# A change to a kernel

A Trainium2 kernel in raw Bass. Each change is traced through the code before it is run; then its result is given, and at the end why.

## The inputs

From the reference program:

~~~python
kernel_name = 'mk_xattn_ffn_d2_seqx_r8_5e05f7'
~~~

The reference program's inputs, by name, type and shape:

~~~text
x: float32 [128, 64, 128]
ctx_1024: float32 [128, 64, 128]
mask_BxS2_bf0: bool [128, 64]
L0_xattn_Wq: float32 [128, 128]
L0_xattn_bq: float32 [128]
L0_xattn_Wk: float32 [128, 128]
L0_xattn_bk: float32 [128]
L0_xattn_Wv: float32 [128, 128]
L0_xattn_bv: float32 [128]
L0_xattn_Wo: float32 [128, 128]
L0_xattn_bo: float32 [128]
L0_ffn_norm_scale: float32 [128]
L0_ffn_gate_w: float32 [32, 128]
L0_ffn_gate_b: float32 [32]
L0_ffn_w1: float32 [32, 256, 128]
L0_ffn_b1: float32 [32, 256]
L0_ffn_w2: float32 [32, 128, 128]
L0_ffn_b2: float32 [32, 128]
L1_xattn_Wq: float32 [128, 128]
L1_xattn_bq: float32 [128]
L1_xattn_Wk: float32 [128, 128]
L1_xattn_bk: float32 [128]
L1_xattn_Wv: float32 [128, 128]
L1_xattn_bv: float32 [128]
L1_xattn_Wo: float32 [128, 128]
L1_xattn_bo: float32 [128]
L1_ffn_gate_w: float32 [8, 128]
L1_ffn_w1: float32 [8, 352, 128]
L1_ffn_w3: float32 [8, 352, 128]
L1_ffn_w2: float32 [8, 128, 352]
~~~

## The kernel

This version passes the check below. Parts that the changes do not touch are left out, as marked.

~~~python
from contextlib import ExitStack
from functools import partial
import concourse.bass as bass
from concourse import mybir
F32 = mybir.dt.float32
BF16 = mybir.dt.bfloat16
F16 = mybir.dt.float16
I32 = mybir.dt.int32
U32 = mybir.dt.uint32
U8 = mybir.dt.uint8
ALU = mybir.AluOpType
ACT = mybir.ActivationFunctionType
AX = mybir.AxisListType
P = 128
B, S, D = 128, 64, 128
# ... lines 16 to 18 left out
TILES = TOKENS // P
ITERS = TILES // 2
# ... lines 21 to 42 left out
class Step:
# ... lines 44 to 49 left out
    def at(self, k):
        return Step(self.m, self.c + k, self.base)
    def first(self, k):
        return isinstance(self.g, int) and self.g < k
# ... lines 54 to 59 left out
    def at(self, k):
        return Quad(self.m4, self.c + k, self.base)
def hold(eng, sem, value):
    eng.wait_ge(sem, value)
    eng.nop(nofuse=True)
def build(nc, a, out, ts, ys, bias_parts):
    with ExitStack() as ctx:
# ... lines 67 to 70 left out
        bank = [ctx.enter_context(nc.psum_tensor(f"bank{i}", [P, 512], F32)) for i in range(8)]
        X = sb("X", [P, TILES, D])
# ... lines 73 to 88 left out
        before = sb("before", [P, P], BF16)
# ... lines 90 to 199 left out
                for k in range(K0):
                    nc.vector.memset(flags[:, k:k + 1], float((K0 - k) * FLAG))
                    nc.vector.scalar_tensor_tensor(rank_of[:, k * P:(k + 1) * P], ident[:], float((K0 - k) * FLAG),
                                                   before_f, ALU.mult, ALU.add)
            def output_bias(pe):
                pe.wait_ge(const_in, 32)
                pe.wait_ge(wm_in, 16)
                for q in range(2):
                    last = nc.tensor.matmul(bank[0][:, q * D:(q + 1) * D], bias_t[:, 6 + q:7 + q].broadcast_to([P, P]),
                                            Wm[:, 4 * q + 3, :], start=True, stop=True)
                last.then_inc(bv_wo, 1)
            def clear_values(pool):
                for q in range(2):
                    nc.gpsimd.memset(Vp[q][:], 0.0).then_inc(setup_pool, 1)
            return {f.__name__: f for f in (load_constants, load_experts, store_bias_parts, load_weights, fill, convert,
                                            output_bias, clear_values)}
        x_rows = a["x"].rearrange("b s d -> (b s) d").rearrange("(i p) d -> p i d", p=P)
        ctx_rows = a["ctx_1024"].rearrange("b s d -> (b s) d").rearrange("(i p) d -> p i d", p=P)
        ts_rows = ts.rearrange("(i p) d -> p i d", p=P)
        ys_rows = ys.rearrange("(g c p) d -> g p c d", c=GROUP, p=P)
        x_in = [sem(f"x_in{q}") for q in range(2)]
        ctx_in = [sem(f"ctx_in{q}") for q in range(2)]
        t_stored = [sem(f"t_stored{q}") for q in range(2)]
        gathered = [sem(f"gathered{q}") for q in range(2)]
        weights_out = sem("weights_out")
# ... lines 225 to 231 stand in the diff
            place[0] = 0
            ctx_t = carve2(2 * D)
            xn = carve2(2 * D)
            CX = carve2(4 * D)
            QKs = carve2(4 * D)
            Qt, Kt = [v[:, 0:2 * D] for v in QKs], [v[:, 2 * D:4 * D] for v in QKs]
            QKe, QKr = (carve(4 * D), carve(4 * D)) if layer else (None, None)
            Kbd, Qbd = carve2(1024), carve2(1024)
            Mk = None if layer else carve2(2 * S, BF16)
            mxT = carve(2 * P)
            Pt = [carve(512) for _ in range(UNITS)]
            rec = carve(2 * D)
            aoT = carve2(2 * D)
            t = carve2(2 * D)
            tT = carve2(2 * D)
            lg, tp, ta = carve2(2 * (E1 if layer else E0)), carve2(16), carve2(16, U32)
            small = {n: carve2(w) for n, w in (("st_a", 12), ("mv_a", 4), ("ve_a", 2), ("rs_a", 2), ("mm_a", 2), ("st_r", 12),
                                               ("mv_r", 4), ("ve_r", 4), ("rs_r", 4), ("nm", 2), ("nm_a", 2), ("mm", 4),
# ... lines 250 to 256 stand in the diff
            gw = gate_w[:, E0:E0 + E1] if layer else gate_w[:, 0:E0]
            U_, O_, R_, M_, P_ = bank[0:4], bank[4], bank[5], bank[6], bank[7]
            base = layer * ITERS
            def tiles(buf, i):
                return buf[:, bass.ds(i.n * 2, 2), :]
            constants = None if layer else setup()
            def bodies(eng, body, rest=None):
                at = lambda n: body(Step(0, n, base), lambda k: 0 <= n + k < ITERS)
                for n in range(-4, 4):
                    at(n)
                    if n == -1 and rest:
                        rest(eng)
# ... lines 269 to 275 stand in the diff
                def _(sp):
                    def load(i):
                        q = i.par
                        if not i.first(2):
                            sp.wait_ge(s["cx_psum"], i.g - 1)
                        if not layer:
                            sp.dma_start(tiles(X, i), x_rows[:, bass.ds(i.n * 2, 2), :]).then_inc(x_in[q], 16)
                        sp.dma_start(ctx_t[q].rearrange("p (i d) -> p i d", i=2),
                                     ctx_rows[:, bass.ds(i.n * 2, 2), :]).then_inc(ctx_in[q], 16)
                    def store(i):
                        sp.wait_ge(s["t_ready"], i.g + 1)
                        sp.dma_start(ts_rows[:, bass.ds(i.n * 2, 2), 0:D],
                                     t[i.par].rearrange("p (i d) -> p i d", i=2)).then_inc(t_stored[i.par], 16)
                    for n in range(STORE_LAG):
                        load(Step(0, n, base))
                        if not layer and n == 0:
                            constants["load_constants"](sp)
                        if not layer and n >= 2:
                            constants["load_experts"](sp, n - 2)
                    if not layer:
                        constants["store_bias_parts"](sp)
                    if layer:
                        sp.dma_start(W1a, a["w13_1"]).then_inc(expert_in, 16)
                        sp.dma_start(W1b, a["w2_1"]).then_inc(expert_in, 16)
                    with sp.Fori(STORE_LAG // 2, ITERS // 2) as m:
# ... lines 301 to 303 left out
                    for n in range(ITERS - STORE_LAG, ITERS):
                        store(Step(0, n, base))
                    for q in range(2):
                        sp.wait_ge(t_stored[q], 16 * (ITERS + base) // 2)
# ... lines 308 to 312 left out
                def _(pool):
# ... lines 314 to 322 left out
                    def scale_inputs(i):
                        ve, rs = small["ve_a"][i.par], small["rs_a"][i.par]
                        if not layer:
                            hold(pool, s["moments_a"], i.g + 1)
                            nc.gpsimd.tensor_scalar(ve, small["mv_a"][i.par].rearrange("p (i c) -> p i c", i=2)[:, :, 1],
# ... lines 328 to 330 left out
                        if layer:
                            pool.wait_ge(s["neg_a"], i.n + 1)
                            pool.wait_ge(s["rstd_a"], i.g + 1)
                            pool.nop(nofuse=True)
                            nc.gpsimd.tensor_tensor(small["mm_a"][i.par], rs, small["nm_a"][i.par], ALU.mult
                                                    ).then_inc(s["mean_a"], 1)
                    def spread(i, dst, src, done):
                        nc.gpsimd.tensor_tensor(
                            dst[i.par].rearrange("p (b j k) -> p b j k", b=4, j=4),
                            src[i.par].rearrange("p (b k) -> p b k", b=4).unsqueeze(2).broadcast_to([P, 4, 4, S]),
                            head_of[:].unsqueeze(1).unsqueeze(3).broadcast_to([P, 4, 4, S]),
                            ALU.mult).then_inc(s[done], 1)
                    def scale_outputs(i):
                        q = i.par
                        ve, rs, nm = small["ve_r"][q], small["rs_r"][q], small["nm"][q]
                        moments = small["mv_r"][q].rearrange("p (i c) -> p i c", i=2)
                        mean, var = moments[:, :, 0], moments[:, :, 1]
                        w = 2 if layer else 4
                        if not layer:
                            hold(pool, s["moments_r"], i.g + 1)
                            nc.gpsimd.tensor_scalar(ve[:, 2:4], var, 1.0 + EPS, EPS * EPS, ALU.mult, ALU.add)
                            nc.gpsimd.tensor_scalar(ve[:, 0:2], var, EPS, None, ALU.add).then_inc(s["pool_r"], 1)
                            nc.gpsimd.tensor_scalar(nm, mean, -1.0, None, ALU.mult).then_inc(s["mean_r"], 1)
                        pool.wait_ge(s["pool_r"], i.g + 1)
                        nc.gpsimd.tensor_tensor(rs[:, 0:w], ve[:, 0:w], power[:, 0:w], ALU.pow).then_inc(s["mean_r"], 1)
                        if layer:
                            pool.wait_ge(s["neg_r"], i.n + 1)
                        pool.wait_ge(s["mean_r"], i.n + 1 + 2 * ITERS if layer else i.n * 2 + 2)
                        last = nc.gpsimd.tensor_tensor(
                            small["mm"][q][:, 0:w].rearrange("p (c i) -> p c i", i=2),
                            rs[:, 0:w].rearrange("p (c i) -> p c i", i=2),
                            nm.unsqueeze(1).broadcast_to([P, w // 2, 2]), ALU.mult)
                        if not layer:
                            last = nc.gpsimd.tensor_scalar(small["rs1"][q], rs[:, 0:2], 1.0, None, ALU.add)
                        last.then_inc(s["rstd_r"], 1)
                    def keep_top(i):
                        hold(pool, s["chosen"], i.g + 1)
                        nc.gpsimd.tensor_copy(tiles(top, i), tp[i.par].rearrange("p (i e) -> p i e", i=2))
# ... lines 369 to 376 stand in the diff
                        if on(1):
                            if not nx.first(2):
                                pool.wait_ge(s["t_psum"], (nx.g - 1) * UNITS)
                            if isinstance(nx.n, int) and nx.n == 0:
                                pool.wait_ge(setup_dve, 1)
                                pool.wait_ge(const_in, 32)
                            pool.nop(nofuse=True)
                            nc.gpsimd.tensor_copy(Mk[nx.par].rearrange("p (i s) -> p i s", i=2),
                                                  tiles(mask_rows, nx)).then_inc(s["mask_here"], 1)
                            pool.wait_ge(s["keys"], nx.n + 1)
# ... lines 387 to 394 stand in the diff
                        if on(-2):
                            scale_outputs(i.at(-2))
                        if on(5):
                            gather(i.at(5), 1)
                        if on(3):
                            scale_inputs(i.at(3))
                        if on(5):
                            gather(i.at(5), 2)
                        if on(-4):
                            keep_top(i.at(-4))
                        if on(5):
                            gather(i.at(5), 3)
                    if layer:
                        for n in range(-5, ITERS + 4):
                            body_with_gathers(Step(0, n, base), lambda k: 0 <= n + k < ITERS)
                    else:
                        constants["clear_values"](pool)
                        bodies(pool, body)
                @block.vector
                def _(dve):
                    def stats(i, st, mv, stats_sem, moments_sem):
                        q = i.par
                        for j in range(2):
                            nc.vector.bn_stats(st[q][:, 6 * j:6 * j + 6],
                                               X[:, bass.ds(i.n * 2 + j, 1), :].rearrange("p i d -> p (i d)")
# ... lines 420 to 424 left out
                        if layer:
                            hold(dve, s[moments_sem], i.g + 1)
                            moments = mv[q].rearrange("p (i c) -> p i c", i=2)
                            at_output = mv is small["mv_r"]
                            nc.vector.tensor_scalar(small["nm" if at_output else "nm_a"][q], moments[:, :, 0], -1.0, None,
                                                    ALU.mult).then_inc(s["neg_r" if at_output else "neg_a"], 1)
                            nc.vector.tensor_scalar((small["ve_r"] if mv is small["mv_r"] else small["ve_a"])[q][:, 0:2],
                                                    moments[:, :, 1], EPS, None, ALU.add
                                                    ).then_inc(s["pool_r" if mv is small["mv_r"] else "eps_a"], 1)
                    def combine(i):
                        q = i.par
                        hold(dve, gathered[q], (i.half + 1) * 16 * 2 * K0)
                        nc.vector.tensor_reduce(rows_sum.rearrange("p (i d) -> p i d", i=2),
                                                gb[q].rearrange("p (i k d) -> p i d k", i=2, k=K0), AX.X, ALU.add
                                                ).then_inc(s["row_sum"], 1)
                        hold(dve, s["row_sum"], i.n + 1)
                        nc.vector.tensor_tensor(tiles(X, i), tiles(X, i), rows_sum.rearrange("p (i d) -> p i d", i=2),
                                                ALU.add).then_inc(s["combined"], 1)
                    def offsets(i):
                        q = i.par
                        dve.wait_ge(s["rstd_a"], i.g + 1)
                        for j in range(2):
                            last = nc.vector.tensor_scalar(
                                small["mm_a"][q][:, j:j + 1], small["mv_a"][q][:, 2 * j:2 * j + 1],
                                small["rs_a"][q][:, j:j + 1], -1.0, ALU.mult, ALU.mult)
                        last.then_inc(s["mean_a"], 1)
                    def score_unit(i, r):
                        g4 = i.g * UNITS
                        dve.wait_ge(s["score_psum"], g4 + r + 1)
                        nc.vector.tensor_reduce(mx[:].rearrange("p (w c) -> p w c", w=2)[:, :, 32 * r:32 * r + 4],
                                                U_[r][:, :].rearrange("p (w j k) -> p w j k", w=2, j=4), AX.X, ALU.max
                                                ).then_inc(s["score_max"], 1)
                    def max_rows(i):
                        dve.wait_ge(s["mx_psum"], i.g + 1)
# ... lines 459 to 465 stand in the diff
                            nc.vector.tensor_copy(dst, src).then_inc(s["logits"], 1)
                        else:
                            nc.vector.tensor_tensor(dst, src, gate_b[:].unsqueeze(1).broadcast_to([P, 2, E0]),
                                                    ALU.add).then_inc(s["logits"], 1)
                    def choose(i):
                        q = i.par
                        if not i.first(2):
                            dve.wait_ge(s["top_kept"], i.g - 1)
                        hold(dve, s["logits"], i.g + 1)
                        for j in range(2):
                            nc.vector.max(tp[q][:, 8 * j:8 * j + 8], lg[q][:, j * n_e:(j + 1) * n_e]
                                          ).then_inc(s["top8"], 1)
                        hold(dve, s["top8"], i.g * 2 + 2)
                        for j in range(2):
                            last = nc.vector.max_index(ta[q][:, 8 * j:8 * j + 8], tp[q][:, 8 * j:8 * j + 8],
                                                       lg[q][:, j * n_e:(j + 1) * n_e])
                        last.then_inc(s["chosen"], 1)
                    def divide(i):
                        q = i.par
                        dve.wait_ge(s["o_psum"], i.g + 1)
                        nc.vector.reciprocal(rec, O_[:, 2 * D:4 * D]).then_inc(s["o_recip"], 1)
                        dve.wait_ge(s["o_recip"], i.g + 1)
                        nc.vector.tensor_tensor(aoT[q], O_[:, 0:2 * D], rec, ALU.mult).then_inc(s["o_normed"], 1)
                    def weigh(i, buf, src, b0, b1, tab, done):
                        for h, b in ((0, b0), (1, b1)):
                            at = slice(h * 2 * D, (h + 1) * 2 * D)
                            last = nc.vector.scalar_tensor_tensor(
                                buf[:, at].rearrange("p (b s) -> p b s", s=S),
                                src[:, at].rearrange("p (b s) -> p b s", s=S), b,
                                tab[:].unsqueeze(1).broadcast_to([P, 4, S]), ALU.add, ALU.mult)
                        last.then_inc(s[done], 1)
                    def rotate(i):
                        dve.wait_ge(s["rot_psum"], i.n + 1)
                        weigh(i, QKr, M_, bias_t[:, 4:5], bias_t[:, 5:6], sin, "rot")
                        dve.wait_ge(s["rot"], i.n + 1)
                        nc.vector.tensor_tensor(QKs[i.par], QKe, QKr, ALU.add).then_inc(s["rope"], 1)
                    def add_output(i):
                        hold(dve, s["wo_psum"], i.g + 1)
                        nc.vector.tensor_tensor(tiles(X, i), R_[:, 0:2 * D].rearrange("p (i d) -> p i d", i=2),
                                                tiles(X, i), ALU.add).then_inc(s["added"], 1)
                    def output_stats(i):
# ... lines 507 to 513 stand in the diff
                        if on(0):
                            for r in range(UNITS):
                                score_unit(i, r)
                            max_rows(i)
                        if on(-1):
# ... lines 519 to 532 stand in the diff
                            for r in range(UNITS):
                                score_unit(i, r)
                        if on(-1):
                            divide(pv)
                        if on(1):
                            dve.wait_ge(s["qk_psum"], nx.g + 1)
                            if not (isinstance(nx.n, int) and nx.n < 1):
                                dve.wait_ge(s["rope"], nx.n)
                            weigh(nx, QKe, P_, bq, bk, cos, "qk")
                            rotate(nx)
                        if on(-3):
                            read_logits(p3)
                        if on(3):
                            hold(dve, s["combined"], i.at(3).n + 1)
                            stats(i.at(3), small["st_a"], small["mv_a"], "stats_a", "moments_a")
                        if on(4):
                            combine(i.at(4))
                        if on(-1):
                            add_output(pv)
                        if on(-3):
                            choose(p3)
                        if on(-1):
                            output_stats(pv)
                    if not layer:
                        constants["fill"](dve)
                    bodies(dve, body_with_sums if layer else body, None if layer else constants["convert"])
                @block.scalar
                def _(act):
                    def exps(i, r):
                        act.wait_ge(s["t_psum"], i.g * UNITS + r + 1)
                        nc.scalar.activation(Pt[r], U_[r][:, :], ACT.Exp, scale=SCALE).then_inc(s["probs"], 1)
                    def projections(i):
                        if layer:
                            act.wait_ge(s["rope"], i.n + 1)
                            for dst, src, done in ((Kbd, Kt, "kbd"), (Qbd, Qt, "qbd")):
                                for j in range(4):
                                    last = nc.scalar.activation(
                                        dst[i.par].rearrange("p (b j k) -> p b j k", b=4, j=4)[:, :, j, :],
                                        src[i.par].rearrange("p (b k) -> p b k", b=4), ACT.Copy,
                                        scale=head_of[:, j:j + 1])
                                last.then_inc(s[done], 1)
                        else:
# ... lines 575 to 578 left out
                            nc.scalar.activation(Kt[i.par], P_[:, 2 * D:4 * D], ACT.Identity, bias=bk
                                                 ).then_inc(s["keys"], 1)
                            nc.scalar.activation(Qt[i.par], P_[:, 0:2 * D], ACT.Identity, bias=bq
# ... lines 582 to 584 left out
                        for u in range(2):
                            rows = slice(64 * u, 64 * u + 64)
                            last = nc.scalar.activation(
                                Vp[i.par][rows, :].rearrange("p (g j c) -> p g j c", g=16, j=2)
                                [:, :, :, u * HD:(u + 1) * HD],
                                P_[rows, :].rearrange("p (g j u d) -> p g j u d", g=16, j=2, u=2)[:, :, :, u, :],
                                ACT.Copy)
                        last.then_inc(s["vbd"], 1)
                    def expert_rows(i):
                        q = i.par
                        act.wait_ge(s["rstd_r"], i.g + 1)
                        if not i.first(2):
                            act.wait_ge(t_stored[q], 16 * (i.half + base // 2))
                            act.wait_ge(s["tt_psum"], i.g - 1)
                        act.nop(nofuse=True)
                        mm, rs = small["mm"][q], small["rs_r"][q]
                        c = 0 if layer else 2
                        for j in range(2):
                            last = nc.scalar.activation(
                                t[q][:, j * D:(j + 1) * D],
                                X[:, bass.ds(i.n * 2 + j, 1), :].rearrange("p i d -> p (i d)"), ACT.Identity,
                                bias=mm[:, c + j:c + j + 1], scale=rs[:, c + j:c + j + 1])
                        last.then_inc(s["t_ready"], 1)
                    def add_normalised(i):
                        q = i.par
                        act.wait_ge(s["t_ready"], i.g + 1)
# ... lines 611 to 618 stand in the diff
                        act.nop(nofuse=True)
                        for j in range(2):
                            last = nc.scalar.activation(
                                xn[q][:, j * D:(j + 1) * D],
                                X[:, bass.ds(i.n * 2 + j, 1), :].rearrange("p i d -> p (i d)"), ACT.Identity,
# ... lines 624 to 642 stand in the diff
                        if on(0) and layer:
                            act.wait_ge(s["mx_psum"], i.g + 1)
                            nc.scalar.activation(mxT, R_[:, 0:2 * P], ACT.Copy).then_inc(s["mx_here"], 1)
                        if on(0):
                            for r in range(UNITS):
                                exps(i, r)
                        if on(1) and layer:
                            projections(nx)
                        if on(2) and not layer:
                            normalise(ex)
                    if not layer:
                        constants["load_weights"](act)
                    bodies(act, body)
                @block.tensor
                def _(pe):
                    tiles_rb = [(r, b) for b in range(2) for r in range(UNITS)]
                    def scores(i):
                        if not layer and isinstance(i.n, int) and i.n == 0:
                            pe.wait_ge(setup_dve, 1)
                            pe.wait_ge(bo_split, 1)
                        pe.wait_ge(s["kbd"], i.g + 1)
                        pe.wait_ge(s["rope"] if layer else s["queries"], i.n + 1)
                        if not i.first(1):
                            pe.wait_ge(s["probs"], i.g * UNITS)
                        if not layer:
                            pe.wait_ge(s["mask_here"], i.n + 1)
                        pe.nop(nofuse=True)
# ... lines 670 to 688 left out
                    def maxima(i):
                        pe.wait_ge(s["score_max"], (i.g + 1) * UNITS)
                        for w in range(2):
                            last = nc.tensor.transpose(R_[:, w * P:(w + 1) * P], mx[:, w * P:(w + 1) * P], ident[:])
# ... lines 693 to 721 left out
                    def values(i):
                        pe.wait_ge(s["vbd"], i.g + 1)
                        pe.wait_ge(s["probs"], (i.g + 1) * UNITS)
                        if not i.first(1):
                            pe.wait_ge(s["o_normed"], i.g)
                        pe.nop(nofuse=True)
# ... lines 728 to 756 left out
                                         ).then_inc(done, 1)
                    def next_values(i):
                        pe.wait_ge(s["qk"] if layer else s["queries"], i.n + 1)
                        for b in range(4):
                            for u in range(2):
                                last = nc.tensor.matmul(P_[64 * u:64 * u + 64, b * P:(b + 1) * P],
                                                        CX[i.par][:, b * S:(b + 1) * S], wv, start=True, stop=True)
                        last.then_inc(s["v_psum"], 1)
                    def output(i):
                        pe.wait_ge(s["o_normed"], i.g + 1)
                        if not layer and isinstance(i.n, int) and i.n == 0:
                            pe.wait_ge(bo_split, 11)
                        nc.tensor.matmul(R_[:, 0:2 * D].rearrange("p (w d) -> p w d", w=2), ones_b[:],
                                         bo3[layer][:].unsqueeze(1).broadcast_to([P, 2, D]), start=True, stop=False,
                                         skip_group_check=True)
                        for w in range(2):
                            last = nc.tensor.matmul(R_[:, w * P:(w + 1) * P],
                                                    aoT[i.par][:, w * P:(w + 1) * P], wo, start=False, stop=True,
                                                    skip_group_check=True)
                        last.then_inc(s["wo_psum"], 1)
                    def rows_turned(i):
                        pe.wait_ge(s["t_ready"], i.g + 1)
                        for w in range(2):
                            last = nc.tensor.transpose(M_[:, w * P:(w + 1) * P],
                                                       t[i.par][:, w * P:(w + 1) * P], ident[:])
# ... lines 782 to 798 stand in the diff
                        if on(1):
                            pe.wait_ge(s["cx"], nx.g + 1)
# ... lines 801 to 827 stand in the diff
                            scores(i)
                        if on(-1):
                            values(pv)
                        if on(1):
                            pe.wait_ge(s["cx"], nx.g + 1)
                            if on(0):
                                pe.wait_ge(s["vbd"], i.g + 1)
                            projections(nx, P_, wq, wk, s["qk_psum"])
                        if on(-3):
                            rows_turned(p3)
                        if on(-2):
                            pe.wait_ge(s["added"], pv.g)
                        if on(0):
                            maxima(i)
                            turned(i)
                        if on(1):
                            if on(-3):
# ... lines 845 to 858 stand in the diff
                                pe.wait_ge(s["rot"], nx.n + 1)
                            inputs(ex)
                    if not layer:
                        constants["output_bias"](pe)
                    bodies(pe, body_with_rotation if layer else body)
        chain = sem("chain")
        chained = [0]
        hot = sem("hot")
        ranks = sem("ranks")
        expo = sem("expo")
        at_least = sem("at_least")
        owner = sem("owner")
        slot_iota = sem("slot_iota")
        counted = sem("counted")
        def inverse_iotas(K, NT):
            return carve(NT * K, F16), carve(TILES // 4)
        def slots(layer):
            E, K = (2 * E1, K1) if layer else (E0, K0)
            NT = SLOT_TILES[layer]
            TE = TILES * E
            chunks = TE // 512
            place[0] = 0
            iota_s, ids = inverse_iotas(K, NT)
            oh = carve(TE * K, BF16)
            CT, POS = carve(TE), carve(TE)
# ... lines 884 to 911 left out
            with nc.Block() as block:
# ... lines 913 to 924 left out
                def _(dve):
# ... lines 926 to 940 left out
                    if layer:
                        late = at_b.rearrange("p (c k i r) -> p c k i r", c=chunks, k=K, r=4)
                        assert EARLY // w == chunks - 1
                        link(nc.vector.tensor_scalar(late[:, chunks - 1, :, EARLY % w:, :],
                                                     late[:, chunks - 1, :, EARLY % w:, :], float(E1), None, ALU.add))
# ... lines 946 to 1014 left out
                def _(act):
# ... lines 1016 to 1022 left out
                    if not layer:
                        act.wait_ge(expert_in, 128)
                        flat = W[:, 0:E0 * 256]
                        nc.scalar.activation(flat, flat, ACT.Copy, scale=bias_t[:, 8:9])
# ... lines 1027 to 1050 left out
        def invert(layer):
            K = K1 if layer else K0
# ... lines 1053 to 1064 left out
            with nc.Block() as block:
# ... lines 1066 to 1109 left out
                def _(act):
                    if not layer:
                        nc.scalar.activation(b12_all, ones_f[:].broadcast_to([P, b12_words]), ACT.Copy, scale=0.0
                                             ).then_inc(b_moved, 1)
                    for n in range(PAIRS):
# ... lines 1115 to 1118 left out
                        for j in range(2):
                            at = (2 * n + j) % QUARTER
                            last = nc.scalar.activation(
                                by_id[c].rearrange("p (i k s) -> p i k s", i=2, k=K)[:, j, :, :],
                                hot_low[c].rearrange("p (i s k) -> p i k s", i=2, k=K)[:, j, :, :], ACT.Copy,
                                scale=ids[:, at:at + 1])
# ... lines 1125 to 1143 left out
        e = {n: sem(n) for n in ("xt_psum", "xt", "h_psum", "clipped", "gated", "hidden", "ht_psum", "ht", "y_psum",
# ... lines 1145 to 1162 left out
        def final_add(dve, n, gb, res):
# ... lines 1164 to 1167 left out
            dve.nop(nofuse=True)
            for k in range(K1):
                for j in range(2):
                    xt = X[:, 2 * n + j, :]
                    at = (j * K1 + k) * D
                    src = xt if k == 0 else res[r][:, j * D:(j + 1) * D]
                    last = nc.vector.scalar_tensor_tensor(
                        res[r][:, j * D:(j + 1) * D], gb[q][:, at:at + D],
                        wts[:, 2 * n + j, k:k + 1], src, ALU.mult, ALU.add)
# ... lines 1177 to 1226 left out
        def transposed_rows(i, pe, XE, A_):
            pe.wait_ge(slots_in[i.quad], (i.fourth + i.base // 4 + 1) * 16 * GROUP)
            if not i.first(2):
                pe.wait_ge(e["xt"], i.g - 1)
# ... lines 1231 to 1239 left out
        def experts0():
# ... lines 1241 to 1249 left out
            with nc.Block() as block:
# ... lines 1251 to 1263 left out
                def _(pe):
                    held = [ctx.enter_context(pe.register(f"experts{q}")) for q in range(2)]
                    def hidden(i, half, own):
                        if half == 0:
                            pe.wait_ge(e["xt"], i.g + 1)
                        if not i.first(2):
                            pe.wait_ge(e["clipped"], (i.g - 2) * 2 + half + 1)
                        pe.nop(nofuse=True)
# ... lines 1272 to 1279 left out
                    def body(i, ahead, main, behind):
                        nx, pv = i.at(1), i.at(-1)
# ... lines 1282 to 1286 left out
                        if behind:
                            pe.wait_ge(e["hidden"], pv.g + 1)
                            if not pv.first(1):
                                pe.wait_ge(e["ht"], pv.g)
                            for c in range(GROUP):
                                last = nc.tensor.transpose(C_[:, c * P:(c + 1) * P],
                                                           HA[pv.par][:, c * P:(c + 1) * P], ident[:])
# ... lines 1294 to 1296 left out
                        own_before = digits(word_of(held[pv.par]), E0) if behind else None
                        if ahead:
                            pe.reg_load(held[nx.par], group_experts[0:1, bass.ds(nx.n, 1)])
                        if behind:
                            pe.wait_ge(e["ht"], pv.g + 1)
                            if not pv.first(1):
                                pe.wait_ge(e["y"], pv.g)
                            pe.nop(nofuse=True)
                            for c in range(GROUP):
# ... lines 1306 to 1309 left out
                                last = nc.tensor.matmul(y, AT[pv.par][:, c * P:(c + 1) * P],
# ... lines 1311 to 1315 left out
                def _(act):
                    def body(i, ahead, main, behind):
                        nx, pv = i.at(1), i.at(-1)
                        if ahead:
                            act.wait_ge(e["xt_psum"], nx.g + 1)
                            nc.scalar.activation(XT[nx.par], A_[nx.par][:, :], ACT.Copy).then_inc(e["xt"], 1)
                        if behind:
                            act.wait_ge(e["ht_psum"], pv.g + 1)
                            nc.scalar.activation(AT[pv.par], C_[:, :], ACT.Copy).then_inc(e["ht"], 1)
# ... lines 1325 to 1329 left out
                def _(dve):
                    def row_weights(i):
                        dve.wait_ge(slots_in[i.quad], (i.fourth + 1) * 16 * GROUP)
                        dve.nop(nofuse=True)
# ... lines 1334 to 1343 left out
                    def body(i, ahead, main, behind):
                        nx, pv = i.at(1), i.at(-1)
# ... lines 1346 to 1361 left out
                        if behind:
                            dve.wait_ge(e["y_psum"], pv.g + 1)
                            if not pv.first(2):
                                dve.wait_ge(results_out[pv.par], pv.half * 16)
                            dve.nop(nofuse=True)
                            nc.vector.tensor_tensor(YE[pv.par].rearrange("p (c d) -> p c d", c=GROUP),
                                                    Y_[:, :].rearrange("p (c d) -> p c d", c=GROUP),
                                                    row_w[pv.quad].unsqueeze(2).broadcast_to([P, GROUP, D]), ALU.mult
                                                    ).then_inc(e["y"], 1)
                    pipeline_in_quads(dve, groups, 0, body)
        def experts1():
# ... lines 1373 to 1382 left out
            with nc.Block() as block:
# ... lines 1384 to 1386 left out
                def _(pool):
# ... lines 1388 to 1393 left out
                    pool.nop(nofuse=True)
# ... lines 1395 to 1398 left out
                    pool.nop(nofuse=True)
                    for n in range(EARLY // 2, ITERS):
                        final_gather(pool, n, gb)
                @block.sync
                def _(sp):
# ... lines 1404 to 1411 left out
                    for n in range(overlapped, ITERS):
                        final_store(sp, n, res)
                    for q in range(2):
                        sp.wait_ge(stored[q], 16 * ITERS // 2)
# ... lines 1416 to 1441 left out
                def _(pe):
                    held = [ctx.enter_context(pe.register(f"experts_1_{q}")) for q in range(2)]
                    own = {}
                    def body(i, c, lag1, lag2, main, ahead):
# ... lines 1446 to 1448 left out
                        if main and c == 0:
                            hold(pe, e["xt"], i.g + 1)
# ... lines 1451 to 1460 left out
                        if lag2:
# ... lines 1462 to 1466 left out
                            pe.nop(nofuse=True)
# ... lines 1468 to 1483 left out
                        if ahead:
# ... lines 1485 to 1487 left out
                            pe.wait_ge(e["xt"], nx.g)
# ... lines 1489 to 1494 left out
                def _(act):
                    def body(i, c, lag1, lag2, main, ahead):
# ... lines 1497 to 1507 left out
                        if ahead:
                            nx = i.at(1)
                            act.wait_ge(e["xt_psum"], nx.g + 1)
                            nc.scalar.activation(XT[nx.par], A_[:, :], ACT.Copy).then_inc(e["xt"], 1)
                    tiles_of(act, body)
                @block.vector
                def _(dve):
# ... lines 1515 to 1530 left out
                    for n in range(overlapped, ITERS):
# ... lines 1532 to 1593 left out
~~~

## The check

Each version is built for the chip and then run in the instruction-level simulator with its race detector on. The run must end, and the outputs must be finite and agree with the reference within bounds. A version can fail by a data race, a semaphore race, a deadlock, NaN or inf, wrong values, a read of memory that it has not written, or a refusal by the build. The simulator fills memory that was never written with NaN and refuses most reads of bytes that still belong to an earlier tile. The race detector takes semaphore waits and drains, with what follows from them, as order. Queue order serves between TensorE's matmuls and transposes, except in the row-tile case below; on another engine it does not order a compute instruction's write after an earlier compute instruction's read, whatever the distance. It also counts as data races, when nothing orders them, two engines on one PSUM bank and 32-partition quadrant, reads included; two matmuls from different row tiles of one tiling mode into one bank and quadrant; and two Pool instructions in which different Q7 cores both read or both write the same 16 partitions, the cores being counted from each operand's start partition. A wait on an engine's compute instruction covers its earlier compute instructions. Most reads of SBUF or PSUM bytes last written under another tensor's name are refused, padding included.

## Change 1, to the kernel above

~~~diff
--- before.py
+++ after.py
@@ -225,7 +225,7 @@
         names = ("stats_a", "moments_a", "eps_a", "rstd_a", "normed", "cx_psum", "cx", "v_psum", "vbd", "qk_psum",
                  "qk", "rot_psum", "rot", "keys", "queries", "rope", "kbd", "qbd", "score_psum", "score_max", "mx_psum",
                  "mx_here", "t_psum", "probs", "o_psum", "o_recip", "o_normed", "wo_psum",
-                 "added", "stats_r", "moments_r", "pool_r", "rstd_r", "mean_r", "neg_r", "neg_a", "t_ready", "tt_psum", "tt",
+                 "added", "stats_r", "moments_r", "pool_r", "rstd_r", "mean_r", "neg_r", "neg_a", "rows_added", "t_ready", "tt_psum", "tt",
                  "gate_psum", "logits", "top8", "chosen", "top_kept", "row_sum", "combined", "mask_here", "mean_a")
         s = {n: sem(n) for n in names}
         def attention(layer):
@@ -250,7 +250,6 @@
                                                ("rs1", 2))}
             gb = carve2(2 * K0 * D) if layer else None
             rows_sum = carve(2 * D) if layer else None
-            late = 3 if layer else 2
             wq, wk, wv, wo = (Wm[:, 4 * layer + n, :] for n in range(4))
             bq, bk = bias_t[:, 2 * layer:2 * layer + 1], bias_t[:, 2 * layer + 1:2 * layer + 2]
             n_e = E1 if layer else E0
@@ -269,7 +268,7 @@
                 with eng.Fori(2, (ITERS - 4) // 2) as m:
                     for c in range(2):
                         body(Step(m, c, base), lambda k: True)
-                for n in range(ITERS - 4, ITERS + 4):
+                for n in range(ITERS - 4, ITERS + 5):
                     at(n)
             with nc.Block() as block:
                 @block.sync
@@ -369,8 +368,10 @@
                         nc.gpsimd.tensor_copy(tiles(top_at, i), ta[i.par].rearrange("p (i e) -> p i e", i=2)
                                               ).then_inc(s["top_kept"], 1)
                     def body(i, on):
-                        ex, nx, pp, p3 = i.at(2), i.at(1), i.at(-2), i.at(-3)
+                        ex, nx, pp, p4 = i.at(2), i.at(1), i.at(-2), i.at(-4)
                         if on(-2):
+                            if not pp.first(2):
+                                pool.wait_ge(s["rows_added"], pp.g - 1)
                             scale_outputs(pp)
                         if on(2):
                             scale_inputs(ex)
@@ -387,8 +388,8 @@
                             spread(nx, Kbd, Kt, "kbd")
                             pool.wait_ge(s["queries"], nx.n + 1)
                             spread(nx, Qbd, Qt, "qbd")
-                        if on(-3):
-                            keep_top(p3)
+                        if on(-4):
+                            keep_top(p4)
                     def body_with_gathers(i, on):
                         if on(5):
                             gather(i.at(5), 0)
@@ -459,7 +460,7 @@
                         nc.vector.tensor_copy(mxT, R_[:, 0:2 * P]).then_inc(s["mx_here"], 1)
                     def read_logits(i):
                         dve.wait_ge(s["gate_psum"], i.g + 1)
-                        src = R_[:, 0:2 * n_e].rearrange("p (i e) -> p i e", i=2)
+                        src = R_[:, 2 * D:2 * D + 2 * n_e].rearrange("p (i e) -> p i e", i=2)
                         q = i.par
                         dst = lg[q][:, 0:2 * n_e].rearrange("p (i e) -> p i e", i=2)
                         if layer:
@@ -507,7 +508,7 @@
                         hold(dve, s["added"], i.g + 1)
                         stats(i, small["st_r"], small["mv_r"], "stats_r", "moments_r")
                     def body(i, on):
-                        ex, pv, pp = i.at(2), i.at(-1), i.at(-2)
+                        ex, pv, p3 = i.at(2), i.at(-1), i.at(-3)
                         if on(2):
                             hold(dve, x_in[ex.par], (ex.half + 1) * 16)
                             stats(ex, small["st_a"], small["mv_a"], "stats_a", "moments_a")
@@ -519,14 +520,12 @@
                             divide(pv)
                         if on(2):
                             offsets(ex)
+                        if on(-3):
+                            read_logits(p3)
+                            choose(p3)
                         if on(-1):
                             add_output(pv)
-                        if on(-2):
-                            read_logits(pp)
-                        if on(-1):
                             output_stats(pv)
-                        if on(-2):
-                            choose(pp)
                     def body_with_sums(i, on):
                         nx, pv, p3 = i.at(1), i.at(-1), i.at(-3)
                         if on(0):
@@ -611,8 +610,9 @@
                         act.nop(nofuse=True)
                         for j in range(2):
                             xt = X[:, bass.ds(i.n * 2 + j, 1), :].rearrange("p i d -> p (i d)")
-                            nc.scalar.activation(xt, xt, ACT.Identity, bias=small["mm"][q][:, j:j + 1],
-                                                 scale=small["rs1"][q][:, j:j + 1])
+                            last = nc.scalar.activation(xt, xt, ACT.Identity, bias=small["mm"][q][:, j:j + 1],
+                                                        scale=small["rs1"][q][:, j:j + 1])
+                        last.then_inc(s["rows_added"], 1)
                     def normalise(i):
                         q = i.par
                         act.wait_ge(s["mean_a"], i.g + 1)
@@ -624,19 +624,19 @@
                                 bias=small["mm_a"][q][:, j:j + 1], scale=small["rs_a"][q][:, j:j + 1])
                         last.then_inc(s["normed"], 1)
                     def body(i, on):
-                        ex, nx, old = i.at(2), i.at(1), i.at(-late)
+                        ex, nx, old = i.at(2), i.at(1), i.at(-3)
                         if on(1):
                             act.wait_ge(s["cx_psum"], nx.g + 1)
                             nc.scalar.activation(CX[nx.par], M_[:, :], ACT.Copy).then_inc(s["cx"], 1)
                         if on(0):
                             place_values(i)
-                        if on(-late):
+                        if on(-3):
                             expert_rows(old)
                             act.wait_ge(s["tt_psum"], old.g + 1)
                             nc.scalar.activation(tT[old.par], M_[:, 0:2 * D], ACT.Copy).then_inc(s["tt"], 1)
                         if on(1) and not layer:
                             projections(nx)
-                        if on(-late) and not layer:
+                        if on(-3) and not layer:
                             add_normalised(old)
                         if on(2) and layer:
                             normalise(ex)
@@ -782,17 +782,20 @@
                         last.then_inc(s["tt_psum"], 1)
                     def gate(i):
                         pe.wait_ge(s["tt"], i.g + 1)
+                        if not i.first(1):
+                            pe.wait_ge(s["logits"], i.g)
+                        pe.nop(nofuse=True)
                         for w in range(2):
-                            last = nc.tensor.matmul(R_[:, w * n_e:(w + 1) * n_e],
+                            last = nc.tensor.matmul(R_[:, 2 * D + w * n_e:2 * D + (w + 1) * n_e],
                                                     tT[i.par][:, w * P:(w + 1) * P], gw, start=True, stop=True)
                         last.then_inc(s["gate_psum"], 1)
                     def body(i, on):
-                        nx, pv, pp = (i.at(k) for k in (1, -1, -2))
+                        nx, pv, p3 = (i.at(k) for k in (1, -1, -3))
                         if on(0):
                             scores(i)
                         if on(1):
-                            if on(-3):
-                                pe.wait_ge(s["tt"], pp.g)
+                            if on(-4):
+                                pe.wait_ge(s["tt"], p3.g)
                             inputs(nx)
                         if on(-1):
                             values(pv)
@@ -801,27 +804,19 @@
                             if on(0):
                                 pe.wait_ge(s["vbd"], i.g + 1)
                             projections(nx, P_, wq, wk, s["qk_psum"])
+                        if on(-3):
+                            rows_turned(p3)
                         if on(-2):
-                            rows_turned(pp)
+                            pe.wait_ge(s["added"], pv.g)
                         if on(0):
-                            if on(-3):
-                                pe.wait_ge(s["logits"], pp.g)
-                            elif on(-1):
-                                pe.wait_ge(s["added"], pv.g)
                             maxima(i)
                             turned(i)
+                        if on(-3):
+                            gate(p3)
                         if on(-1):
-                            if not on(0) and on(-3):
-                                pe.wait_ge(s["logits"], pp.g)
                             output(pv)
                         if on(1):
                             next_values(nx)
-                        if on(-2):
-                            if on(-1):
-                                pe.wait_ge(s["added"], pv.g + 1)
-                            else:
-                                pe.wait_ge(s["logits"], pp.g)
-                            gate(pp)
                     def body_with_rotation(i, on):
                         ex, nx, pv, p3 = (i.at(k) for k in (2, 1, -1, -3))
                         if on(0):
@@ -845,14 +840,10 @@
                                 pe.wait_ge(s["tt"], p3.g + 1)
                             projections(nx, M_, Wm[:, 8, :], Wm[:, 9, :], s["rot_psum"])
                         if on(-3):
-                            if not on(-2):
-                                pe.wait_ge(s["logits"], p3.g)
                             gate(p3)
                         if on(1):
                             next_values(nx)
                         if on(-1):
-                            if on(-3):
-                                pe.wait_ge(s["logits"], p3.g + 1)
                             output(pv)
                         if on(2):
                             if on(1):
~~~

### Trace

1. Hunks in order.
- `names`: adds semaphore `rows_added`.
- `late` is removed; the ACT lag becomes 3 on both layers.
- `bodies`: the tail runs to `ITERS + 4`.
- Pool `body` (layer 0): waits on `rows_added` before `scale_outputs(pp)`; `keep_top` moves to lag 4.
- `read_logits` reads `R_` (bank 5) at columns `2*D` onward.
- DVE `body`: `read_logits` and `choose` move to lag 3, ahead of `add_output`.
- `add_normalised` increments `rows_added`.
- ACT `body`: lag 3 for `expert_rows`, the `tT` copy and `add_normalised`.
- `gate`: waits `logits >= i.g`, writes `R_` from column 256.
- PE `body`: `rows_turned` and `gate` at lag 3; `gate` now precedes `output`; the waits on `logits` and `added` are replaced.
- `body_with_rotation`: drops `logits >= p3.g` and `logits >= p3.g + 1`.

2. Loop structure. The prologue runs n = -4..3 with the true `on`; the `Fori` covers n = 4..ITERS-5 with `on` always true. There lag 4 gives iteration 0 or later, which is valid. In the tail at n = ITERS+4, `on(-4)` tests ITERS < ITERS and is false, so the extra trip emits nothing. `keep_top(ITERS-1)` falls at n = ITERS+3, inside both ranges.

3. Columns. `gate` writes 256 + w·n_e to 256 + (w+1)·n_e, and `read_logits` reads 256 to 256 + 2·n_e: the two agree. The bank has 512 fp32 columns, so 2·n_e must be at most 256; the old code kept these logits at column 0, and E0, E1 stand in lines left out. `output` writes columns 0..255, as do `maxima` and the `mxT` copy. The bytes are disjoint, the bank is the same, and all accesses span 128 partitions.

4. Accumulation bits. `gate` uses `start=True`, clearing the bits of bank 5. `output` follows with its own `start=True` over columns 0..255 and two `start=False` matmuls. No `gate` matmul falls between those three, and clearing bits leaves the logits data in place. Values are unaffected here.

5. Does bank 5 have two engines on it at once, layer 0? PE body n issues:
`gate(p3)` → `last.then_inc(s["gate_psum"], 1)`, then `output(pv)`.
DVE body n runs:
`divide(pv)` (increments `o_normed`), `offsets(ex)`, `read_logits(p3)` with `dve.wait_ge(s["gate_psum"], i.g + 1)`, `choose(p3)`, `add_output(pv)`.
First trip with both, n = 3, base 0: `gate(0)` waits `tt >= 1`, has no `logits` wait as `first(1)` holds, and raises `gate_psum` to 1. `read_logits(0)` is released by `gate_psum >= 1` and reads bank 5 columns 256 onward. PE goes straight to `output(2)`, whose only wait is `pe.wait_ge(s["o_normed"], i.g + 1)`, that is `o_normed >= 3`. That value comes from `divide(2)`, which DVE issues before `read_logits(0)` in the same body. So it says nothing about the later read.

6. Other direction: is `read_logits(0)` after `output(2)`? It waits on `gate_psum >= 1` alone, incremented by a matmul earlier than `output(2)`; `wo_psum >= 3` is awaited only afterwards, in `add_output(2)`. All of `output` is printed and holds no wait on `logits`. The new wait in `gate`, `logits >= i.g`, covers `read_logits(i-1)` only: at n = 4, `gate(1)` waits `logits >= 1`, which is one body too late for `output(2)`. Hence the matmuls of `output(2)` into bank 5 and the DVE read of bank 5 are unordered both ways. The Trainium skill, page "PSUM — Partial Sum Buffer", states that a different address in the same bank and quadrant still collides, and the check counts such a pair as a data race. The same holds at n = 10 (`read_logits(7)` against `output(9)`) and up to n = ITERS, the last trip with `on(-1)`.

7. Layer 1, the removed waits. Before the change, `pe.wait_ge(s["logits"], p3.g + 1)` stood before `output(pv)`, ordering it after `read_logits(p3)`. It is gone. DVE `body_with_sums` has `divide(pv)` before `read_logits(p3)` and `add_output(pv)` after it, the same pattern as step 5, so the pair is unordered there too. The other removed wait, `logits >= p3.g` in the tail, is replaced by the one in `gate`.

8. Remaining bank 5 pairs, layer 0. `maxima(n)` follows `added >= pv.g` = n-1, raised by `add_output(n-2)` in DVE body n-1, which comes after `read_logits(n-4)`; a wait covers earlier instructions of that engine, so both reads are closed. `gate(n-3)` against the `max_rows(n)` copy: `turned` stands in lines left out, so its wait on `mx_here` is not visible. In the tail, n = ITERS+1: `added >= ITERS` precedes `gate(ITERS-2)`, which orders it after the last `add_output`.

9. Bank 6 (`M_`), layer 0. `inputs(nx)` waits `tt >= p3.g` = n-3, the copy of iteration n-4 made in ACT body n-1. At n = 4 that is `tt >= 1`, reachable. `rows_turned(n-3)` follows `cx >= nx.g + 1`, so the `CX` copy is finished. In the tail, `rows_turned(k)` waits `t_ready >= k+1`, raised after the `tT` copy of k-1 on ACT, which it covers.

10. Small buffers with lag 3. Pool `scale_outputs(k)` in body k+2 rewrites `mm`, `rs_r`, `rs1` of parity k; the readers of k-2 are `expert_rows` and `add_normalised` in ACT body k+1. `rows_added >= k-1` is reached by `add_normalised(k-2)` and covers both: k = 2 needs 1, the last k needs ITERS-2. Only layer 0 increments it and only layer 0 waits on it. DVE `stats` rewriting `mv_r` for k+2 against Pool reading k: formerly `add_output(k+2)` in body k+3 came after chains through `t_ready`; now `read_logits(k)` precedes it in body k+3, and `gate_psum` ← `tt` ← `t_ready` ← `rstd_r >= k+1` supplies the order.

11. Can the waits form a cycle? PE body n needs `logits >= n-3` (DVE body n-1), `t_ready >= n-2` (ACT body n, needing `rstd_r` from Pool body n-1, which needs `rows_added` from ACT body n-2 and `moments_r` from DVE body n-2). DVE body n's `read_logits` needs `gate` of PE body n, which needs only earlier DVE work (`score_unit`, `max_rows`). `values(pv)` is issued before `gate`, so `divide` is served. `choose(k)` needs `top_kept >= k-1`, from Pool body k+2, and `keep_top(k)` in Pool body k+4 needs `chosen` from DVE body k+3. Pool body k+2 ends after ACT `projections(k+3)` of ACT body k+2, before DVE body k+3's `choose`. Every edge points backwards. SP `store` waits for `t_ready` one body later; `STORE_LAG` is in lines left out, while layer 1 uses the same SP code with lag 3 under the same constant.

12. Weighing. No new tensor is allocated, only one semaphore; operands stay legal; values and counts agree. The one fault that holds on every schedule is the missing order between `output(pv)` and `read_logits(p3)` on bank 5, first at n = 3 of layer 0 and again in layer 1. The forecast is a data race reported as a PSUM bank conflict between TensorE and VectorE.

Verdict before the run: it fails with a data race (chance of passing: 4 in 100).

### Result

The version failed with a data race.

~~~text
PsumBankConflict: PSUM bank conflict (core 0): PE WRITE(bank5) and the earlier DVE READ(bank5) both use PSUM bank 5, partitions 0-31, and nothing orders them: the earlier instruction is DVE instruction #106 and engine PE is only synchronized with DVE instructions through #103.
Prior Instruction I-708 : DVE TensorTensor wait:S[gate_psum]>=1 out=[dt.float32@arena_set+11392:[[15904, 128], [1, 64]]] in=[dt.float32@bank5_set+256:[[512, 128], [1, 64]], dt.float32@fixed_set+629:[[917, 128], [0, 2], [1, 32]]] op=AluOpType.add  update:S[logits]++1
Current Instruction I-2217 :  PE Matmult wait:S[o_normed]>=3 out=[dt.float32@bank5_set:[[512, 128], [1, 256]]] in=[dt.bfloat16@bo3_0_set:[[128, 128], [0, 2], [1, 128]], dt.bfloat16@ones_b_set:[[128, 128], [1, 128]]] start_tensor_calc=True stop_tensor_calc=False tile_size=(128, 128) tile_position=(0, 0) 
~~~

## Trying a fix

Step 6 found it: with `o_normed>=3` the PE write is `output(2)`, and the DVE read at `bank5_set+256`, instruction #106 waiting `gate_psum>=1`, is `read_logits(0)`; PE's order reaches only #103. Step 7 names the layer 1 twin. Both outputs need `logits >= p3.g + 1`.

~~~diff
--- before.py
+++ after.py
@@ -815,4 +815,6 @@
                             gate(p3)
                         if on(-1):
+                            if on(-3):
+                                pe.wait_ge(s["logits"], p3.g + 1)
                             output(pv)
                         if on(1):
@@ -845,4 +847,6 @@
                             next_values(nx)
                         if on(-1):
+                            if on(-3):
+                                pe.wait_ge(s["logits"], p3.g + 1)
                             output(pv)
                         if on(2):
~~~

Each wait puts the output matmuls after the logits read of the same body. No cycle shows: `gate(p3)` is already issued, and before `read_logits(p3)` DVE needs `values(pv)` but not `output(pv)`. The counts match one `logits` increment per step, `base` included. The remaining risk is a fault hidden behind the first one, in the lag 3 buffers, the SP loads and stores or bank 6, where left-out lines count. Chance of passing: 85 in 100.

The patched version passed the check.

The run reports no further fault in the patched version; it was not run on a chip. The patch cures the fault: `output(pv)` now follows the `read_logits(p3)` that it raced. It gives up the overlap of those two, and on layer 1 it restores one wait that the change had removed. No run tested the layer 1 edit alone, so its need rests on the code.

## Why change 1 failed

The deciding rule is in the Trainium skill, "PSUM — Partial Sum Buffer": two engines that access disjoint columns of one bank and quadrant at the same time still collide. In the original layer 0, `gate` came after `output` behind an `added` wait, and the next trip waited for `logits >= pp.g` before its bank 5 writes. Layer 1 had the `logits` wait before `output`. A chip would be harmed when the accesses overlap: status 1004 and possibly wrong logits (not run).

The trace in hindsight. Steps 5 and 6 decided it. Step 3 is false in "`output` writes columns 0..255, as do `maxima` and the `mxT` copy": the `mxT` copy reads those columns. Step 3's doubt on 2·n_e is settled for layer 0 by the message, which shows 64 columns, and the patched version keeps the same columns on both layers. Step 7's layer 1 fault is absent from the patched version, which restores that wait; its failure was not run. Step 8 rested on the left-out `turned`, and step 11 on the left-out `STORE_LAG`. The patched version alters neither and passes the check.

To carry over. When two results are moved to disjoint columns of one PSUM bank and waits are dropped, check each pair of accesses that two engines make to the same bank and quadrant. Waits, directly or through a chain, must put one of the two after the other, in either direction. A TensorE wait on an instruction that the other engine issues before its read does not put the write after that read.
